# A change to a kernel

A Trainium2 kernel in raw Bass. Each change is traced through the code before it is run; then its result is given, and at the end why.

## The inputs

From the reference program:

~~~python
kernel_name = 'mk_conv_attn_hybrid_d4_conv_nchw256_r4_712b72'
~~~

The reference program's inputs, by name, type and shape:

~~~text
x: float32 [32, 64, 16, 16]
L0_conv_W: float32 [64, 4]
L0_conv_b: float32 [64]
L1_conv_Wq: float32 [64, 64]
L1_conv_bq: float32 [64]
L1_conv_Wkv: float32 [128, 64]
L1_conv_bkv: float32 [128]
L1_conv_Wproj: float32 [64, 64]
L1_conv_bproj: float32 [64]
L1_conv_dwc_w: float32 [8, 1, 5, 5]
L1_conv_dwc_b: float32 [8]
L1_conv_scale_param: float32 [1, 1, 64]
L2_attn_fc_w: float32 [64, 64]
L2_attn_fc_b: float32 [64]
L2_attn_score_w: float32 [64]
L2_ffn_gate_w: float32 [64, 16]
L2_ffn_gate_b: float32 [16]
L2_ffn_w1: float32 [16, 64, 128]
L2_ffn_w2: float32 [16, 64, 128]
L2_ffn_w3: float32 [16, 128, 64]
L3_attn_qkv_w: float32 [64, 1024]
L3_attn_qkv_b: float32 [1024]
L3_attn_lunchbox: float32 [64, 32]
L3_attn_proj_w: float32 [512, 64]
L3_attn_proj_b: float32 [64]
L3_ffn_gate_w: float32 [64, 16]
L3_ffn_gate_b: float32 [16]
L3_ffn_w1: float32 [16, 64, 128]
L3_ffn_w2: float32 [16, 64, 128]
L3_ffn_w3: float32 [16, 128, 64]
~~~

## The kernel

This version passes the check below. Parts that the changes do not touch are left out, as marked.

~~~python
from contextlib import ExitStack
import numpy as np
import concourse.bass as bass
from concourse import mybir
F32 = mybir.dt.float32
F32R = mybir.dt.float32r
ALU = mybir.AluOpType
ACT = mybir.ActivationFunctionType
AX = mybir.AxisListType
B, C, HH, WW = 32, 64, 16, 16
N = HH * WW
P = 128
# ... lines 13 to 31 left out
def stage_norm(nc, sem, A, K, Xc, xn, wqkv, brow, rows2, wproj, rowk, epsv):
    with ExitStack() as st:
        def sb(name, shape, dt=F32):
            return st.enter_context(nc.sbuf_tensor(name, shape, dt))
# ... lines 36 to 57 left out
        scale_in, bias_in, exp_in, exp_out, ln_in, ln_out = (sem("n_" + n) for n in ("sc", "bi", "ei", "eo", "li", "lo"))
# ... lines 59 to 190 left out
def stage_qkv(nc, sem, A, K, xn, wqkv, brow, rows2, rowk, epsv, QKf, V, FM, S):
    with ExitStack() as st:
        def sb(name, shape, dt=F32):
            return st.enter_context(nc.sbuf_tensor(name, shape, dt))
# ... lines 195 to 350 left out
def stage_attend(nc, sem, A, K, Xc, QKf, V, FM, wproj, X, WR, XD, zeros, zeroed, weights_in):
    with ExitStack() as st:
        def sb(name, shape, dt=F32):
            return st.enter_context(nc.sbuf_tensor(name, shape, dt))
# ... lines 355 to 369 left out
        with nc.Block() as block:
            @block.sync
            def _(sp):
# ... lines 373 to 378 left out
                for part in range(PARTS):
# ... lines 380 to 484 left out
class LayerNorm:
# ... lines 486 to 526 left out
    def sum(self, dve, then, g):
        s = self.cols(self.mean, g)
        then(dve.tensor_reduce(s, self.rows(self.X, g), AX.X, ALU.add))
        dve.tensor_scalar(s, s, -1.0 / C, None, ALU.mult).then_inc(self.mean_done, 1)
# ... lines 531 to 546 left out
    def part_vector(self, dve, then, part, more=lambda g: None):
        groups = (2 * part, 2 * part + 1)
        for step in (self.sum, lambda dve, then, g: self.center(dve, g), self.variance, self.normalize):
# ... lines 550 to 553 left out
    def vector(self, dve, then):
        for g in range(G + 3):
            if g < G:
                self.sum(dve, then, g)
# ... lines 558 to 572 left out
def stage_pool(nc, sem, A, K, X, LW):
    with ExitStack() as st:
        def sb(name, shape, dt=F32):
            return st.enter_context(nc.sbuf_tensor(name, shape, dt))
# ... lines 577 to 596 left out
        exp_in, exp_out, a_ready, spread, scanned = (sem("p_" + n) for n in ("xi", "xo", "ar", "sp", "sc"))
# ... lines 598 to 626 left out
                ln.pool(pool)
                pool.wait_ge(a_ready, 1)
                weigh(pool, 1)
                add(pool, 0)
            @block.tensor
            def _(pe):
                pe.wait_ge(loaded, 96)
                pe.transpose(ps[:, 7, 0:C], wf[:].rearrange("p a c -> p (a c)"), K["ident"][0:C, 0:C]).then_inc(w_mm, 1)
                for k in range(Q // 2):
                    pe.wait_ge(normed, k * 2 // QG + 1)
                    if k >= 2:
                        pe.wait_ge(ht_ev, k - 1)
                    for u in range(4):
                        ins = pe.transpose(ps[:, k % 2, u * P:(u + 1) * P], H[:, 2 * k + u // 2, u % 2, :], K["ident"][:])
                    ins.then_inc(ht_mm, 1)
                pe.wait_ge(w_ev, 2)
                for k in range(Q // 2):
                    pe.wait_ge(ht_ev, k + 1)
                    if k >= 2:
                        pe.wait_ge(tanh_done, k - 1)
                    pe.matmul(ps[:, 2 + k % 2, :], wbd[:].rearrange("p b c -> p (b c)"),
                              HT[:, 4 * k:4 * k + 4].rearrange("p a n -> p (a n)"), start=True, stop=True
                              ).then_inc(fc_mm, 1)
                for k in range(2 * Q):
                    pe.wait_ge(tanh_done, k // 4 + 1)
                    ins = pe.matmul(ps[:, 4, 2 * k:2 * k + 2], QT[:, k, :], sw[:], start=True, stop=True)
                ins.then_inc(e_mm, 1)
            @block.scalar
            def _(act):
                ln.scalar(act)
                for k in range(Q // 2):
                    act.wait_ge(ht_mm, k + 1)
                    act.copy(HT[:, 4 * k:4 * k + 4].rearrange("p a n -> p (a n)"), ps[:, k % 2, :]).then_inc(ht_ev, 1)
                for k in range(Q // 2):
                    act.wait_ge(fc_mm, k + 1)
                    act.activation(QT[:, 4 * k:4 * k + 4].rearrange("p a n -> p (a n)"), ps[:, 2 + k % 2, :],
                                   ACT.Tanh, bias=fb[:]).then_inc(tanh_done, 1)
                act.wait_ge(exp_in, 2)
                act.activation(ex[:], dd[:], ACT.Exp).then_inc(exp_out, 1)
                act.wait_ge(a_ready, 1)
                for par in range(2):
                    act.copy(AE[:, par].rearrange("p (c b) -> p c b", b=B),
                             co[:, par, 0:1, :].to_broadcast([P, C, B])).then_inc(spread, 1)
            @block.vector
            def _(dve):
                then = counter(dve, own_v)
                ln.vector(dve, then)
                dve.wait_ge(w_mm, 1)
                dve.wait_ge(zeroed, 2)
                for b2 in range(2):
                    rows = slice(b2 * C, b2 * C + C)
                    dve.tensor_copy(wbd[rows, b2, :], ps[rows, 7, 0:C]).then_inc(w_ev, 1)
                dve.memset(m[:, :, 0:1], -3e38)
                dve.memset(s[:, :, 0:1], 0.0)
                dve.wait_ge(e_mm, 1)
                then(dve.tensor_copy(e[:].rearrange("p a (q b) -> p a q b", b=2),
                                     ps[:, 4, 0:NT].rearrange("p (q a b) -> p a q b", a=2, b=2)))
                for par in range(2):
                    ins = dve.tensor_tensor_scan(m[:, par, 1:B + 1], e[:, par], e[:, par], -3e38, ALU.max, ALU.max)
                then(ins)
                dve.tensor_tensor(dd[:, :, 0, :], m[:, :, 0:B], m[:, :, 1:B + 1], ALU.subtract).then_inc(exp_in, 1)
                dve.tensor_tensor(dd[:, :, 1, :], e[:], m[:, :, 1:B + 1], ALU.subtract).then_inc(exp_in, 1)
                dve.wait_ge(exp_out, 1)
                for par in range(2):
                    ins = dve.tensor_tensor_scan(s[:, par, 1:B + 1], ex[:, par, 0], ex[:, par, 1], 0.0,
                                                 ALU.mult, ALU.add)
                then(ins)
                then(dve.reciprocal(rs[:], s[:, :, 1:B + 1]))
                dve.tensor_tensor(co[:, :, 1, :], ex[:, :, 1, :], rs[:], ALU.mult)
                then(dve.tensor_tensor(co[:, :, 0, :], ex[:, :, 0, :], rs[:], ALU.mult))
                dve.tensor_tensor(co[:, :, 0, :], co[:, :, 0, :], s[:, :, 0:B], ALU.mult).then_inc(a_ready, 1)
                weigh(dve, 0)
                dve.wait_ge(weighed[0], 1)
                for par in range(2):
                    dve.wait_ge(spread, par + 1)
                    dve.wait_ge(weighed[par], 1)
                    dve.tensor_tensor_scan(BH[:, par], AE[:, par], BH[:, par], 0.0, ALU.mult, ALU.add
                                           ).then_inc(scanned, 1)
                add(dve, 1)
BS = 256
# ... lines 707 to 712 stand in the diff
class Mixture:
    def __init__(self, nc, sem, kept, A, K, X, L, WR, XD, YD, GY_last):
        def sb(name, shape, dt=F32):
            return kept.enter_context(nc.sbuf_tensor(L + name, shape, dt))
        self.nc, self.A, self.K, self.X, self.L, self.WR, self.XD, self.YD = nc, A, K, X, L, WR, XD, YD
        self.mx = sb("mx", [P, PARTS, 6, TH])
        self.slot = sb("slot", [P, PARTS, 2, TH], mybir.dt.int32)
        self.owner = sb("owner", [P, PARTS, NU, UNIT], mybir.dt.int32)
        self.gw, self.gb, self.gwr = sb("gw", [P, E]), sb("gb", [P, E]), sb("gwr", [P, 2, E], F32R)
        self.HL = [None] * PARTS
        self.GY = [None] * (PARTS - 1) + [GY_last]
        def sems(*names):
            return [sem(L + n) for n in names]
        self.g_loaded, self.gw_split, self.normed = sems("gl", "gs", "nm")
# ... lines 727 to 734 stand in the diff
            if name in lent:
                return lent[name]
            return st.enter_context(self.nc.sbuf_tensor(self.L + tag + name, shape, dt))
        self.ps = ps
        self.ln.xm = sb("xm", [P, Q // PARTS, 2, 2 * C])[:] if xm is None else xm
        self.ln.sq = sb("sq", [P, 2, QG * 4 * C])[:] if sq is None else sq
        for part in parts:
            self.HL[part] = sb(f"hl{part}", [P, TH, 2, C])
        self.XS = sb("xs", [P, 4, 4 * P], F32R)
        self.lg, self.key, self.one1 = sb("lg", [P, TH, E]), sb("key", [P, TH, E]), sb("one1", [P, TH, E])
        self.tot, self.cum, self.off = sb("tot", [P, E, TH], F32R), sb("cum", [P, E, TH]), sb("off", [P, E, TH])
        self.nbk = sb("nbk", [P, E, TH * P // BS])
        self.blk = sb("blk", [P, 4, E])
        self.own = sb("own", [P, NBLK, E])
        self.ownf = sb("ownf", [P, NBLK])
        self.slotf = sb("slotf", [P, TH])
    def blocks_room(self, st, sem, outlives):
        def sb(name, shape, dt=F32):
            return st.enter_context(self.nc.sbuf_tensor(self.L + name, shape, dt))
        def sems(*names):
            return [sem(self.L + n) for n in names]
        self.GY = [(outlives or st).enter_context(self.nc.sbuf_tensor(f"{self.L}gy{h}", [P, 2, TH, C], F32))
                   for h in range(PARTS - 1)] + self.GY[-1:]
        self.xb = sb("xb", [P, 4, 4, P])
        self.xt = sb("xt", [P, 2, UNIT * BS], F32R)
        self.wr = sb("wr", [P, 4, 2, UNIT, WC], F32R)
        self.gate = sb("gate", [P, 2, UNIT * BS])
        self.hid = sb("hid", [P, 2, UNIT * BS])
        self.hh = sb("hh", [P, 2, UNIT * BS], F32R)
        self.hlo = sb("hlo", [P, 2, UNIT * BS], F32R)
        self.yb = sb("yb", [P, 4, 4 * C])
        self.own_v, = sems("ov")
        self.x_in, self.stored = (sems(*(f"{n}{j}" for j in range(4))) for n in ("xl", "ys"))
        self.turned, self.xt_out, self.up1, self.up2, self.down = sems("bt", "bx", "b1", "b2", "bd")
        self.w_hi, self.w_lo, self.silu, self.prod, self.h_hi, self.h_lo, self.y_out = sems(
            "wh", "wo", "si", "pr", "hh_", "ho", "yo")
    def free(self, eng, sem, part, n, depth):
        if isinstance(n, int) and n < depth:
            if part:
                eng.wait_ge(sem, part * NU)
        else:
            eng.wait_ge(sem, part * NU + n - depth + 1)
    def steps(self, eng, body):
        for n in range(8):
            body(n, n % 4, n // 4)
        last = (NU - 3) // 4
        with eng.Fori(2, last) as i:
            for j in range(4):
                body(i * 4 + j, j, i)
        for n in range(4 * last, NU):
            body(n, n % 4, n // 4)
    def filled(self, part, j, i):
        return 16 * (part * ((NU + 3 - j % 4) // 4) + i + j // 4 + 1)
    def unit_rows(self, t, n):
        rows = t.rearrange("(n b p s) c -> n p b (s c)", b=UNIT, p=P, s=BS // P)
        return rows[bass.ds(n, 1)].rearrange("n p b c -> p (n b) c")
    def load_gate(self, sp):
        for k in range(2):
            sp.dma_start(self.gw[k * C:(k + 1) * C, :], self.A[self.L + "_gate_w"]).then_inc(self.g_loaded, 16)
        sp.dma_start(self.gb[:], self.A[self.L + "_gate_b"].rearrange("(a c) -> a c", a=1).to_broadcast([P, E])
                     ).then_inc(self.g_loaded, 16)
    def sync(self, sp):
        for part in range(PARTS):
            def load(n, j):
                self.free(sp, self.turned, part, n, 4)
                sp.dma_start(self.xb[:, j % 4].rearrange("p (b s) c -> p b (s c)", b=UNIT),
                             self.unit_rows(self.XD[part], n)).then_inc(self.x_in[j % 4], 16)
            def store(n, j):
                sp.wait_ge(self.y_out, part * NU + n + 1)
                sp.dma_start(self.unit_rows(self.YD[part], n), self.yb[:, j % 4].rearrange("p (b c) -> p b c", b=UNIT)
                             ).then_inc(self.stored[j % 4], 16)
            def step(n, j, i):
                peeled = isinstance(n, int)
                if not peeled or n + 4 < NU:
# ... lines 809 to 815 stand in the diff
            store(NU - 1, (NU - 1) % 4)
        for j in range(4):
            sp.wait_ge(self.stored[j], 16 * PARTS * ((NU + 3 - j) // 4))
    def experts(self, engine, part, n):
        owners = self.owner[0:1, part, bass.ds(n, 1)].rearrange("p n b -> p (n b)")
        _, found = self.nc.values_load_multi_w_load_instructions(owners, engines=[engine], min_val=0, max_val=E - 1)
        return [self.WR[:, bass.ds(e, 1)] for e in found]
    def scatter(self, pool, part):
# ... lines 824 to 841 stand in the diff
        for g in (2 * part, 2 * part + 1):
            pe.wait_ge(self.lo, g + 1)
            for k in range(g * KG, (g + 1) * KG):
                if k >= 2:
                    pe.wait_ge(self.tr_ev, k - 1)
                for u in range(4):
                    ins = pe.transpose(ps[:, k % 2, u * P:(u + 1) * P],
                                       self.HL[part][:, (4 * k + u) % TH].rearrange("p a c -> p (a c)"), K["ident"][:])
                ins.then_inc(self.tr_mm, 1)
            pe.wait_ge(self.gw_split, 2)
            for t in range(g * TG, (g + 1) * TG):
                pe.wait_ge(self.tr_ev, t // 4 + 1)
                ins = pe.matmul(ps[:, 2 + t // TG, t % TG * 2 * E:(t % TG + 1) * 2 * E],
                                self.XS[:, t // 4 % 4, t % 4 * P:(t % 4 + 1) * P],
                                self.gwr[:].rearrange("p a e -> p (a e)"), start=True, stop=True)
                if t % 4 == 3:
                    ins.then_inc(self.lg_mm, 1)
        between()
        pe.wait_ge(self.counted, part + 1)
        m = self.tot[:].rearrange("p e t -> p (e t)")
        pe.matmul(ps[:, 6, :], K["upper"][:], m, start=True, stop=True)
        pe.matmul(ps[:, 7, :], K["ones"][:], m, start=True, stop=True).then_inc(self.ranked, 1)
        pe.wait_ge(self.slotted, 2 * part + 2)
    def tensor(self, pe):
        ps, K = self.ps, self.K
        for part in range(PARTS):
            def turn(n, j, i):
                self.free(pe, self.xt_out, part, n, 2)
                pe.wait_ge(self.x_in[j % 4], self.filled(part, j, i))
                for s in range(4):
                    ins = pe.transpose(ps[:, j % 2, s * P:(s + 1) * P], self.xb[:, j % 4, s], K["ident"][:])
                ins.then_inc(self.turned, 1)
            def up(n, j):
                count = part * NU + n + 1
                pe.wait_ge(self.xt_out, count)
                pe.wait_ge(self.w_lo, count)
                self.free(pe, self.silu, part, n, 2)
                x = self.xt[:, j % 2]
                for bank, c0, done in ((2, 0, self.up1), (4, HID, self.up2)):
                    if bank == 4:
                        self.free(pe, self.prod, part, n, 2)
                    for b in range(UNIT):
                        slots = slice(b * BS, (b + 1) * BS)
                        for k in range(2):
                            ins = pe.matmul(ps[:, bank + j % 2, slots], self.wr[:, j % 4, k, b, c0:c0 + HID], x[:, slots],
                                            start=(k == 0), stop=(k == 1))
                    ins.then_inc(done, 1)
            def down(n, j):
                self.free(pe, self.y_out, part, n, 2)
                pe.wait_ge(self.h_lo, part * NU + n + 1)
                for s in range(4):
                    o = ps[:, 6 + j % 2, s * P:(s + 1) * P].rearrange("p (a c) -> p a c", a=2)
                    for k, h in enumerate((self.hh, self.hlo)):
                        ins = pe.matmul(o, h[:, j % 2, s * P:(s + 1) * P], self.wr[:, j % 4, :, s * P // BS, 2 * HID:WC],
                                        start=(k == 0), stop=(k == 1))
                ins.then_inc(self.down, 1)
            def step(n, j, i):
                if not isinstance(n, int) or n + 3 < NU:
                    turn(n + 3, j + 3, i)
                if not isinstance(n, int) or n + 2 < NU:
                    up(n + 2, j + 2)
                down(n, j)
            for n in range(3):
                turn(n, n, 0)
            for n in range(2):
                up(n, n)
            self.steps(pe, step)
    def route_scalar(self, act, part, between=lambda: None):
        ln, ps = self.ln, self.ps
        KG = NT // G // 4
        groups = (2 * part, 2 * part + 1)
        ln.part_scalar(act, part)
        for g in groups:
            act.wait_ge(self.normed, g + 1)
            act.copy(self.HL[part][:, g % 2 * 4 * KG:(g % 2 + 1) * 4 * KG, 0, :].bitcast(F32R), ln.rows(ln.xm, g)
                     ).then_inc(self.hi, 1)
        for k in range(2 * part * KG, 2 * (part + 1) * KG):
            act.wait_ge(self.tr_mm, k + 1)
            if k >= 4:
                act.wait_ge(self.lg_mm, k - 3)
# ... lines 922 to 925 left out
    def scalar(self, act, weights_in):
        ps = self.ps
        act.wait_ge(*weights_in)
        for part in range(PARTS):
# ... lines 930 to 970 left out
    def route_vector(self, dve, then, part, between=lambda: None):
        nc, ln, ps, K, mx = self.nc, self.ln, self.ps, self.K, self.mx
        full = [P, TH, E]
# ... lines 974 to 987 left out
        dve.wait_ge(self.lg_mm, (part + 1) * TH // 4)
# ... lines 989 to 1007 left out
        then(dve.tensor_scalar(m[:, 4], m[:, 3], 1.0, None, ALU.add))
        then(dve.reciprocal(m[:, 4], m[:, 4]))
        then(dve.tensor_tensor(m[:, 5], m[:, 3], m[:, 4], ALU.mult))
        dve.wait_ge(self.ranked, part + 1)
        flat = "p e t -> p (e t)"
        then(dve.tensor_tensor_scan(self.cum[:].rearrange(flat), K["reset"][:], ps[:, 7, :], 0.0,
                                    ALU.mult, ALU.add))
        n_e = self.cum[:, :, TH - 1:TH]
        nb = self.nbk.shape[2]
        then(dve.tensor_tensor(self.nbk[:], n_e.to_broadcast([P, E, nb]),
                               K["fill"][:, 0:nb].unsqueeze(1).to_broadcast([P, E, nb]), ALU.is_gt))
        then(dve.tensor_reduce(blk[:, 0], self.nbk[:], AX.X, ALU.add))
        then(dve.tensor_tensor_scan(blk[:, 1], K["ones"][:, 0:E].bitcast(F32), blk[:, 0], 0.0, ALU.mult, ALU.add))
        then(dve.tensor_tensor(blk[:, 2], blk[:, 1], blk[:, 0], ALU.subtract))
        then(dve.tensor_scalar(blk[:, 3], blk[:, 2], float(BS), None, ALU.mult))
        then(dve.tensor_tensor(self.off[:].rearrange(flat), self.cum[:].rearrange(flat), ps[:, 7, :], ALU.subtract))
        then(dve.tensor_tensor(self.off[:], self.off[:], blk[:, 3].unsqueeze(2).to_broadcast([P, E, TH]), ALU.add))
        then(dve.tensor_tensor(self.off[:].rearrange(flat), self.off[:].rearrange(flat), ps[:, 6, :], ALU.add))
        for k, one in ((0, one1), (1, key)):
            then(dve.tensor_tensor(lg[:], one[:], by_tile(self.off[:]), ALU.mult))
            then(dve.tensor_reduce(self.slotf[:], lg[:], AX.X, ALU.add))
            dve.tensor_copy(self.slot[:, part, k], self.slotf[:]).then_inc(self.slotted, 1)
            dve.wait_ge(self.slotted, 2 * part + k + 1)
        wide_b = [P, NBLK, E]
        then(dve.tensor_tensor(self.own[:], blk[:, 1].unsqueeze(1).to_broadcast(wide_b),
                               K["iota"][:, 0:NBLK].unsqueeze(2).to_broadcast(wide_b), ALU.is_le))
        then(dve.tensor_reduce(self.ownf[:], self.own[:], AX.X, ALU.add))
        then(dve.tensor_scalar(self.ownf[:], self.ownf[:], float(E - 1), None, ALU.min))
        dve.tensor_copy(self.owner[:, part].rearrange("p n b -> p (n b)"), self.ownf[:]).then_inc(self.owned, 1)
    def vector(self, dve, then):
        ps = self.ps
        for part in range(PARTS):
            dve.wait_ge(self.owned, part + 1)
            def weights(n, j):
                w = self.experts(mybir.EngineType.DVE, part, n)
                dve.wait_ge(self.w_hi, part * NU + n + 1)
                for b in range(UNIT):
                    ins = dve.tensor_tensor(self.wr[:, j % 4, 1, b:b + 1], w[b], self.wr[:, j % 4, 0, b:b + 1].bitcast(F32),
                                            ALU.subtract)
                ins.then_inc(self.w_lo, 1)
            def product(n, j):
                dve.wait_ge(self.silu, part * NU + n + 1)
                dve.wait_ge(self.up2, part * NU + n + 1)
                self.free(dve, self.h_lo, part, n, 2)
                dve.tensor_tensor(self.hid[:, j % 2], self.gate[:, j % 2], ps[:, 4 + j % 2, :], ALU.mult
                                  ).then_inc(self.prod, 1)
            def rest(n, j):
                dve.wait_ge(self.h_hi, part * NU + n + 1)
                dve.tensor_tensor(self.hlo[:, j % 2], self.hid[:, j % 2], self.hh[:, j % 2].bitcast(F32),
                                  ALU.subtract).then_inc(self.h_lo, 1)
            def result(n, j, i):
                dve.wait_ge(self.down, part * NU + n + 1)
                if not isinstance(n, int) or n >= 4:
                    dve.wait_ge(self.stored[j % 4], self.filled(part, j, i) - 16)
                elif part:
                    dve.wait_ge(self.stored[j % 4], 16 * ((NU + 3 - j) // 4))
                y = ps[:, 6 + j % 2, :].rearrange("p (s a c) -> p s c a", s=4, a=2)
                dve.tensor_reduce(self.yb[:, j % 4].rearrange("p (s c) -> p s c", c=C), y, AX.X, ALU.add
                                  ).then_inc(self.y_out, 1)
            def step(n, j, i):
                peeled = isinstance(n, int)
                if peeled and n >= 1:
                    result(n - 1, (j + 3) % 4, (n - 1) // 4)
                if not peeled:
                    result(n - 1, (j + 3) % 4, i if j else i - 1)
                if not peeled or n + 3 < NU:
                    weights(n + 3, j + 3)
                if not peeled or n + 2 < NU:
                    product(n + 2, j + 2)
                if not peeled or n + 1 < NU:
                    rest(n + 1, j + 1)
            for n in range(3):
                weights(n, n)
            for n in range(2):
                product(n, n)
            rest(0, 0)
            self.steps(dve, step)
            result(NU - 1, (NU - 1) % 4, (NU - 1) // 4)
    def combine(self, dve, then, part):
        for j in range(4):
# ... lines 1088 to 1094 stand in the diff
            y = self.GY[part][:, k, j * TQ:(j + 1) * TQ]
            share = self.mx[:, part, 4 + k, j * TQ:(j + 1) * TQ].unsqueeze(2).to_broadcast([P, TQ, C])
            then(dve.tensor_tensor(y, y, share, ALU.mult))
            then(dve.tensor_tensor(x, x, y, ALU.add))
def stage_mixture(nc, sem, mix, first, ready, weights_in, outlives=None):
    with ExitStack() as st:
        ps = st.enter_context(nc.psum_tensor(mix.L + "ps", [P, 8, BANK], F32))
        mix.blocks_room(st, sem, outlives)
        mix.routing_room(st, "m", range(first, PARTS), ps[:], xm=mix.GY[0][:, 0].rearrange("p t c -> p (t c)").rearrange(
            "p (q a c) -> p q a c", a=2, c=2 * C),
            own=mix.GY[0][:, 1].rearrange("p t c -> p (t c)")[:, 0:NBLK * E].rearrange("p (n e) -> p n e", e=E))
        with nc.Block() as block:
            @block.sync
            def _(sp):
                if not first:
                    mix.load_gate(sp)
                mix.sync(sp)
            @block.gpsimd
            def _(pool):
                pool.wait_ge(*ready)
                for part in range(first, PARTS):
                    mix.scatter(pool, part)
                for part in range(PARTS - 1):
                    mix.gather(pool, part)
            @block.tensor
            def _(pe):
                for part in range(first, PARTS):
                    mix.route_tensor(pe, part)
                mix.tensor(pe)
            @block.scalar
            def _(act):
                for part in range(first, PARTS):
                    mix.route_scalar(act, part)
                mix.scalar(act, weights_in)
            @block.vector
            def _(dve):
                then = counter(dve, mix.own_v)
                for part in range(first, PARTS):
                    mix.route_vector(dve, then, part, (lambda: None) if part else (lambda: mix.split_gate(dve)))
                mix.vector(dve, then)
                if outlives is None:
                    for part in range(PARTS - 1):
                        mix.combine(dve, then, part)
def load_linear(sp, A, LW, loaded, zeroed):
    for k in range(2):
        rows = slice(k * C, (k + 1) * C)
        sp.dma_start(LW["wraw"][rows].rearrange("p a c -> p (a c)"), A["L3_attn_qkv_w"]).then_inc(loaded, 16)
        bias = A["L3_attn_qkv_b"].rearrange("(s h d) -> s d h", s=2, d=C)
        sp.dma_start(LW["bq"][rows], bias[0], allow_slow_non_contiguous=True).then_inc(loaded, 16)
        sp.dma_start(LW["bv"][rows], bias[1], allow_slow_non_contiguous=True).then_inc(loaded, 16)
        sp.dma_start(LW["lb"][rows], A["L3_attn_lunchbox"]).then_inc(loaded, 16)
    sp.dma_start(LW["praw"][:], A["L3_attn_proj_w"].rearrange("(j p) o -> p j o", p=P)).then_inc(loaded, 16)
    sp.wait_ge(*zeroed)
    sp.dma_start(LW["pbias"][0:C], A["L3_attn_proj_b"].rearrange("(o a) -> o a", a=1)).then_inc(loaded, 16)
    sp.wait_ge(loaded, 160)
def stage_linear(nc, sem, A, K, X, WR, weights_in, LW, mix, mix_next):
    SCALE = 1.0 / 8.0
    BC = 4
    NC3 = B // BC
    KP = NC3 // PARTS
    BP = B // PARTS
    with ExitStack() as st:
        def sb(name, shape, dt=F32):
            return st.enter_context(nc.sbuf_tensor("l_" + name, shape, dt))
        ps = st.enter_context(nc.psum_tensor("l_ps", [P, 8, BANK], F32))
        xn = sb("xn", [P, B // PARTS, 2, C])
        xT = sb("xT", [P, B // PARTS, P])
        sx = sb("sx", [P, B])
        wv = sb("wv", [P, H3, 2, C])
        wq = sb("wq", [P, H3, 2, C])
        pw = sb("pw", [P, 4, 2, C], F32R)
        wraw, praw, pbias, bq, bv, lb = (LW[n] for n in ("wraw", "praw", "pbias", "bq", "bv", "lb"))
        ls = sb("ls", [P, 1])
        gain = sb("gain", [P, H3, B])
        vg = sb("vg", [P, 4, BC * P])
        vh = sb("vh", [P, 2, H3, BC * P], F32R)
        vl = sb("vl", [P, 2, H3, BC * P], F32R)
        oT = sb("oT", [P, 2, BC, 2, H3, 16])
        own_v, normed, w_ready = (sem("l_" + n) for n in ("ov", "nm", "wr"))
        xt_mm, xt_ev, g_mm, sx_ready = (sem("l_" + n) for n in ("xm", "xe", "gm", "sx"))
# ... lines 1175 to 1187 left out
        def lend(t, a, b):
            return t[:, a * TH * E:(a + 1) * TH * E].rearrange("p (x y) -> p x y", x=b)
        vgf, oTf = vg[:].rearrange("p k n -> p (k n)"), oT[:].rearrange("p g b a h m -> p (g b a h m)")
        mix_next.routing_room(st, "l", range(1), ps[:], sq=ln.sq, xs=vh[:, 0, 0:4],
                              **{name: lend(vgf, k, TH) for k, name in enumerate(("lg", "key", "one1"))},
# ... lines 1193 to 1195 left out
        with nc.Block() as block:
# ... lines 1197 to 1201 left out
            def _(pool):
                mix.gather(pool, PARTS - 1)
                mix_next.scatter(pool, 0)
            @block.tensor
            def _(pe):
# ... lines 1207 to 1260 left out
                for part in range(PARTS):
# ... lines 1262 to 1276 left out
            def _(act):
# ... lines 1278 to 1297 left out
                for part in range(PARTS):
# ... lines 1299 to 1308 left out
            def _(dve):
# ... lines 1310 to 1354 left out
                def last_tokens():
                    mix.combine(dve, then, PARTS - 1)
                    ln.part_vector(dve, then, 1)
                for part in range(PARTS):
# ... lines 1359 to 1375 left out
def stage_out(nc, sem, K, X, out, mix):
    with ExitStack() as st:
        ps = st.enter_context(nc.psum_tensor("o_ps", [P, 4, BANK], F32))
        Y = st.enter_context(nc.sbuf_tensor("o_y", [P, Q, N], F32))
        mm, ev, stored, added = (sem("o_" + n) for n in ("mm", "ev", "st", "ad"))
        out_v = out.rearrange("(q b) c y w -> (b c) q (y w)", b=2)
        with nc.Block() as block:
            @block.gpsimd
            def _(pool):
                mix.gather(pool, PARTS - 1)
            @block.tensor
            def _(pe):
                for k in range(Q // 2):
                    if k >= 4:
                        pe.wait_ge(ev, k - 3)
                    pe.wait_ge(added, 4 * (k + 1))
                    for u in range(4):
                        ins = pe.transpose(ps[:, k % 4, u * P:(u + 1) * P], X[:, 2 * k + u // 2, u % 2, :], K["ident"][:])
                    ins.then_inc(mm, 1)
            def move(eng, copy, k):
                eng.wait_ge(mm, k + 1)
                copy(Y[:, 2 * k:2 * k + 2].rearrange("p q (n a) -> p q a n", a=2),
                     ps[:, k % 4, :].rearrange("p (q a n) -> p q a n", q=2, a=2)).then_inc(ev, 1)
            @block.scalar
            def _(act):
                for k in range(Q // 2):
                    move(act, act.copy, k)
            @block.vector
            def _(dve):
                then = counter(dve, added)
                for part in range(PARTS):
                    mix.combine(dve, then, part)
            @block.sync
            def _(sp):
                for k in range(Q // 2):
                    sp.wait_ge(ev, k + 1)
                    sp.dma_start(out_v[:, 2 * k:2 * k + 2, :], Y[:, 2 * k:2 * k + 2, :]).then_inc(stored, 16)
                sp.wait_ge(stored, 16 * (Q // 2))
def build(nc, A, out):
    with ExitStack() as ctx:
        def sb(name, shape, dt=F32):
            return ctx.enter_context(nc.sbuf_tensor(name, shape, dt))
        used = []
        def sem(name):
            used.append(nc.alloc_semaphore(name=name))
            return used[-1]
        def reuse(keep=()):
            nc.clear_and_free_semaphores([s for s in used if s not in keep])
            nc.all_engine_barrier()
            used[:] = keep
        X = sb("X", [P, Q, 2, 2 * C])
        K = {"ident": sb("ident", [P, P]), "iota": sb("iota", [P, NBLK]),
             "fill": sb("fill", [P, TH * P // BS]), "reset": sb("reset", [P, E * TH]),
             "upper": sb("upper", [P, P], F32R), "ones": sb("ones", [P, P], F32R)}
        XD = [nc.dram_tensor(f"blocks_x{h}", (NBLK * BS, P), F32, kind="Internal").ap() for h in range(PARTS)]
        YD = [nc.dram_tensor(f"blocks_y{h}", (NBLK * BS, C), F32, kind="Internal").ap() for h in range(PARTS)]
        zeroed, weights_in = nc.alloc_semaphore(name="zeroed"), nc.alloc_semaphore(name="weights_in")
        with ExitStack() as st:
            def tmp(name, shape, dt=F32):
                return st.enter_context(nc.sbuf_tensor(name, shape, dt))
            Xc = tmp("Xc", [P, Q, N])
            wproj = tmp("wproj", [P, 2, C])
            FM = tmp("FM", [P, Q, 2, 2 * C])
            V = tmp("V", [P, Q, 2, 2 * C + 4])
            QKf = tmp("QKf", [P, Q, 2, 4 * C])
            with ExitStack() as st2:
                xn = st2.enter_context(nc.sbuf_tensor("xn0", [P, Q, N], F32))
                wqkv = st2.enter_context(nc.sbuf_tensor("wqkv", [P, 3, 2, C], F32))
                brow = st2.enter_context(nc.sbuf_tensor("brow", [P, 3, 2, C], F32R))
                rows2 = st2.enter_context(nc.sbuf_tensor("rows2", [P, P], F32R))
                rowk = st2.enter_context(nc.sbuf_tensor("rowk", [KS * WW, HD, 2, 8], F32))
                epsv = st2.enter_context(nc.sbuf_tensor("epsv", [P, C], F32))
                stage_norm(nc, sem, A, K, Xc, xn, wqkv, brow, rows2, wproj, rowk, epsv)
                stage_qkv(nc, sem, A, K, xn, wqkv, brow, rows2, rowk, epsv, QKf, V, FM,
                          S=X[:].rearrange("p (g q) a c -> p g (q a c)", g=2))
            WR = ctx.enter_context(nc.sbuf_tensor("WR", [P, E, WC], F32, side="right"))
            zeros = ctx.enter_context(nc.sbuf_tensor("zeros", [P, 4 * P], F32, side="right"))
            stage_attend(nc, sem, A, K, Xc, QKf, V, FM, wproj, X, WR, XD, zeros, zeroed, weights_in)
        reuse()
        LW = {name: sb("lw_" + name, [P] + shape) for name, shape in (
            ("wraw", [2 * H3, C]), ("praw", [4, C]), ("pbias", [1]), ("bq", [H3]), ("bv", [H3]), ("lb", [32]))}
        stage_pool(nc, sem, A, K, X, LW)
# ... lines 1458 to 1470 stand in the diff
    for r in range(P):
        for j in range(4):
            n = (r % C) * 4 + j
            jj, ii = np.float32(n % WW) / np.float32(WW - 1), np.float32(n // WW) / np.float32(HH - 1)
            pos[:, j, r] = (jj, ii, np.float32(1) - jj, np.float32(1) - ii, 1)
    pairs = np.kron(np.eye(P // 2), np.full((2, 2), 0.5)).astype(np.float32)
    mask = np.kron(np.eye(P // HD), np.ones((HD, HD))).astype(np.float32)
    selx = np.zeros((KS, KS, WW, KS, WW), np.float32)
    for dy in range(KS):
        for ix in range(WW):
            for jx in range(WW):
                if 0 <= jx - ix + KS // 2 < KS:
                    selx[dy, jx - ix + KS // 2, ix, dy, jx] = 1
    sely = np.zeros((KS, WW, 2, 2 * HH - 1, WW // 2), np.float32)
    for dy in range(KS):
        for jx in range(WW):
            sely[dy, jx, jx % 2, dy - KS // 2 + HH - 1, jx // 2] = 1
    return {
        "k_pos": pos, "k_pairs": pairs, "k_mask": mask, "k_ident": np.eye(P, dtype=np.float32),
        "k_selx": selx.reshape(KS * KS, WW, KS * WW), "k_sely": sely.reshape(KS * WW, 2, -1),
        "k_iota": np.tile(np.arange(NBLK, dtype=np.float32), (P, 1)),
        "k_fill": np.tile(np.arange(TH * P // BS, dtype=np.float32) * BS, (P, 1)),
        "k_reset": np.tile((np.arange(E * TH) % TH > 0).astype(np.float32), (P, 1)),
        "k_upper": np.triu(np.ones((P, P), np.float32), 1),
    }
_INS = ['x', 'L0_conv_W', 'L0_conv_b', 'L1_conv_Wq', 'L1_conv_bq', 'L1_conv_Wkv', 'L1_conv_bkv', 'L1_conv_Wproj',
        'L1_conv_bproj', 'L1_conv_dwc_w', 'L1_conv_dwc_b', 'L1_conv_scale_param', 'L2_attn_fc_w', 'L2_attn_fc_b',
        'L2_attn_score_w', 'L2_ffn_gate_w', 'L2_ffn_gate_b', 'L2_ffn_w1', 'L2_ffn_w2', 'L2_ffn_w3', 'L3_attn_qkv_w',
        'L3_attn_qkv_b', 'L3_attn_lunchbox', 'L3_attn_proj_w', 'L3_attn_proj_b', 'L3_ffn_gate_w', 'L3_ffn_gate_b',
        'L3_ffn_w1', 'L3_ffn_w2', 'L3_ffn_w3']
def kernel(**inputs):
    import concourse.bacc as bacc
    from concourse.bass_utils import run_bass_kernel_spmd
    nc = bacc.Bacc("TRN2", target_bir_lowering=False, num_devices=1)
    arrays, A = {}, {}
    for name, a in [(n, inputs[n]) for n in _INS] + list(shape_constants().items()):
        a = np.ascontiguousarray(a)
        arrays[f"in_{name}"] = a
        A[name] = nc.dram_tensor(f"in_{name}", a.shape, mybir.dt.from_np(a.dtype), kind="ExternalInput").ap()
    out = nc.dram_tensor("out_x", (B, C, HH, WW), F32, kind="ExternalOutput").ap()
    build(nc, A, out)
    r = run_bass_kernel_spmd(nc, [arrays], core_ids=[0])
    return r.results[0]["out_x"]
~~~

## The check

Each version is built for the chip and then run in the instruction-level simulator with its race detector on. The run must end, and the outputs must be finite and agree with the reference within bounds. A version can fail by a data race, a semaphore race, a deadlock, NaN or inf, wrong values, a read of memory that it has not written, or a refusal by the build. The simulator fills memory that was never written with NaN and refuses most reads of bytes that still belong to an earlier tile. The race detector takes semaphore waits and drains, with what follows from them, as order. Queue order serves between TensorE's matmuls and transposes, except in the row-tile case below; on another engine it does not order a compute instruction's write after an earlier compute instruction's read, whatever the distance. It also counts as data races, when nothing orders them, two engines on one PSUM bank and 32-partition quadrant, reads included; two matmuls from different row tiles of one tiling mode into one bank and quadrant; and two Pool instructions in which different Q7 cores both read or both write the same 16 partitions, the cores being counted from each operand's start partition. A wait on an engine's compute instruction covers its earlier compute instructions. Most reads of SBUF or PSUM bytes last written under another tensor's name are refused, padding included.

## Change 1, to the kernel above

~~~diff
--- before.py
+++ after.py
@@ -707,6 +707,7 @@
 PARTS = 2
 TH = NT // PARTS
 UNIT = 2
+FLIGHT = 4
 NU = -(-(2 * TH * P // BS + E - 1) // UNIT)
 NBLK = NU * UNIT
 WC = 2 * HID + C
@@ -727,8 +728,8 @@
         self.hi, self.lo, self.tr_mm, self.tr_ev, self.lg_mm, self.exp_in, self.exp_out = sems(
             "hi", "lo", "tm", "te", "lm", "xi", "xo")
         self.counted, self.ranked, self.owned, self.slotted = sems("cn", "rk", "ow", "sl")
-        self.scattered = sems(*(f"sc{h}" for h in range(PARTS)))
-        self.gathered = sems(*(f"ga{j}" for j in range(PARTS * 4)))
+        self.scattered = [sems(*(f"sc{h}{j}" for j in range(FLIGHT))) for h in range(PARTS)]
+        self.gathered = [sems(*(f"ga{h}{j}" for j in range(FLIGHT))) for h in range(PARTS)]
         self.ln = LayerNorm(nc, sem, kept, L, X, plain_norm_out(lambda: self.ln, None), self.normed, room=0, sq=0)
     def routing_room(self, st, tag, parts, ps, xm=None, sq=None, **lent):
         def sb(name, shape, dt=F32):
@@ -809,7 +810,8 @@
                     load(n + 4, j + 4)
                 if not peeled or n >= 1:
                     store(n - 1, j + 3)
-            sp.wait_ge(self.scattered[part], 16 * 2 * TH)
+            for j in range(FLIGHT):
+                sp.wait_ge(self.scattered[part][j], 16 * 2 * TH // FLIGHT)
             for n in range(4):
                 load(n, n)
             self.steps(sp, step)
@@ -824,18 +826,24 @@
         for k in range(2):
             pool.wait_ge(self.slotted, 2 * part + k + 1)
             for t in range(TH):
+                j, i = t % FLIGHT, (k * TH + t) // FLIGHT
+                if i:
+                    pool.wait_ge(self.scattered[part][j], 16 * i)
                 pool.indirect_dma_start(self.XD[part], bass.IndirectOffsetOnAxis(self.slot[:, part, k, t:t + 1], 0),
                                         self.HL[part][:, t].rearrange("p a c -> p (a c)"), None
-                                        ).then_inc(self.scattered[part], 16)
+                                        ).then_inc(self.scattered[part][j], 16)
     def gather(self, pool, part):
         if part < PARTS - 1:
             for j in range(4):
                 pool.wait_ge(self.stored[j], 16 * (part + 1) * ((NU + 3 - j) // 4))
         for t in range(TH):
             for k in range(2):
+                j, i = (2 * t + k) % FLIGHT, (2 * t + k) // FLIGHT
+                if i:
+                    pool.wait_ge(self.gathered[part][j], 16 * i)
                 pool.indirect_dma_start(self.GY[part][:, k, t], None, self.YD[part],
                                         bass.IndirectOffsetOnAxis(self.slot[:, part, k, t:t + 1], 0)
-                                        ).then_inc(self.gathered[part * 4 + t // (TH // 4)], 16)
+                                        ).then_inc(self.gathered[part][j], 16)
     def route_tensor(self, pe, part, between=lambda: None):
         ps, K = self.ps, self.K
         TG, KG = NT // G, NT // G // 4
@@ -1088,7 +1096,8 @@
             self.combine_quarter(dve, then, part, j)
     def combine_quarter(self, dve, then, part, j):
         TQ = TH // 4
-        dve.wait_ge(self.gathered[part * 4 + j], 16 * 2 * TQ)
+        for k in range(FLIGHT):
+            dve.wait_ge(self.gathered[part][k], 16 * (j + 1) * 2 * TQ // FLIGHT)
         t0 = part * TH + j * TQ
         x = self.X[:].rearrange("p q a (b c) -> p (q a b) c", b=2)[:, t0:t0 + TQ]
         for k in range(2):
@@ -1458,13 +1467,13 @@
         GY_last = sb("gy_last", [P, 2, TH, C])
         mix1 = Mixture(nc, sem, ctx, A, K, X, "L2_ffn", WR, XD, YD, GY_last)
         stage_mixture(nc, sem, mix1, 0, (zeroed, 16 * PARTS), (weights_in, 80))
-        reuse(keep=mix1.gathered)
+        reuse(keep=sum(mix1.gathered, []))
         mix2 = Mixture(nc, sem, ctx, A, K, X, "L3_ffn", WR, XD, YD, GY_last)
         kept = list(used)
         stage_linear(nc, sem, A, K, X, WR, weights_in, LW, mix1, mix2)
-        reuse(keep=[s for s in kept if s not in mix1.gathered])
+        reuse(keep=[s for s in kept if s not in sum(mix1.gathered, [])])
         stage_mixture(nc, sem, mix2, 1, (zeroed, 16 * PARTS), (weights_in, 160), outlives=ctx)
-        reuse(keep=mix2.gathered)
+        reuse(keep=sum(mix2.gathered, []))
         stage_out(nc, sem, K, X, out, mix2)
 def shape_constants():
     pos = np.zeros((5, 4, P), np.float32)
~~~

### Trace

**Step 1. The hunks.**
- Constants: adds the module name `FLIGHT = 4`.
- `__init__`: `scattered` goes from 2 semaphores to a 2×4 nested list, and `gathered` from 8 flat to 2×4 nested.
- `sync`: one wait becomes four, each for `16 * 2 * TH // FLIGHT`.
- `scatter`: adds a Pool wait before each DMA with `i` above 0 and selects semaphore `[part][j]`.
- `gather`: does the same, with index `2 * t + k`.
- `combine_quarter`: one wait per quarter becomes four cumulative waits.
- `build`: three `reuse` calls flatten the nested list.

No tensor, bank, shape or DMA address changes.

**Step 2. Sizes.** `X` holds 32·64·256 = 524288 values as `[128, Q, 2, 128]`, so Q = 16. There are 8192 tokens, or 64 tiles of 128. With `PARTS = 2` this gives TH = 32 and TQ = 8. The old `16 * 2 * TH` of 1024 meant 64 DMAs of 16 each, which matches `scatter`'s two loops.

**Step 3. Scatter counts.** `j, i = t % FLIGHT, (k * TH + t) // FLIGHT`.
- k=0, t=0..3: j=0..3, i=0, no wait.
- t=4: j=0, i=1, wait 16; one DMA has been issued on that semaphore.
- t=31: j=3, i=7, wait 112; seven were issued before (t=3,7,…,27).
- k=1, t=0: j=0, i=8, wait 128; eight were issued (t=0,4,…,28). Because 32 is divisible by 4, the step from k=0 to k=1 keeps the sequence.
- k=1, t=31: j=3, i=15, wait 240, after which the semaphore ends at 256.

Could Pool wait on a value nobody has issued yet? Every wait equals the total of DMAs already issued on that semaphore, and those need no further Pool instruction to finish. No cycle arises here.

**Step 4. The reader of scattered data.** `sp.wait_ge(self.scattered[part][j], 16 * 2 * TH // FLIGHT)` gives 1024 // 4 = 256 on each of four semaphores, exactly the final value of step 3. All 64 DMAs into `XD[part]` are thus covered before the first `load`. For part 1 the second index set is used and starts at 0.

**Step 5. Can different increments meet one scatter wait?** The Trainium skill's DMA page says two in-flight DMAs on one semaphore can fill each other's count, since up to sixteen engines finish independently. Here DMA i on semaphore j is issued only after that semaphore reached 16·i, so at most one is in flight on each. Each multiple of 16 therefore names one set of completed DMAs, and the added wait closes the question.

**Step 6. Gather counts.** `j, i = (2 * t + k) % FLIGHT, (2 * t + k) // FLIGHT`.
- t=0: k=0 → j 0; k=1 → j 1; both i=0.
- t=1: j 2 and 3, i=0.
- t=2, k=0: index 4, j 0, i=1, wait 16.
- t=16, k=1: index 33, j 1, i=8, wait 128, with eight issued.
- t=31, k=1: index 63, j 3, i=15, wait 240; final value 256.

The loop order is t outer, k inner, so the index rises by one per DMA. The earlier `for j in range(4)` over `stored` has finished before `j` is reassigned.

**Step 7. Combine.** Quarter j reads `self.GY[part][:, k, j * TQ:(j + 1) * TQ]`, that is t up to 8j+7 for both k, indices up to 16j+15. On each semaphore these are the first 4(j+1) DMAs, needing 64(j+1). The code waits for `16 * (j + 1) * 2 * TQ // FLIGHT` = 256(j+1)//4 = 64(j+1): 64, 128, 192, 256.

Can a later quarter's DMA satisfy an early wait? Under the one-in-flight rule, reaching 64 means the first four on that semaphore landed; anything beyond is only extra. Later gathers write other columns of `GY`, so `tensor_tensor(y, y, ...)` overlaps none of them. The loop name `k` is rebound afterwards by `for k in range(2)`, harmlessly.

**Step 8. Queue neighbours of the new waits.** In `stage_mixture`, Pool runs scatters, then gathers. The part 1 scatter may now start later, but its data comes from `slotted`, and the producers on VectorE do not wait for scatter completion in the printed lines. In `stage_linear`, `mix.gather` precedes `mix_next.scatter`. The gather waits only for its own DMAs, so VectorE's combine is not needed for Pool to get past the gather. `gather` for the last part has no `stored` wait, but the previous stage's `sp` waited for all `stored` before the barrier.

**Step 9. Clears and keeps.**
- After mix1's stage, `scattered` is cleared. `sp` waited 256 on all eight, so all increments precede the barrier.
- `gathered[0]` was waited to 256 by the combine in that stage, and it is kept; `gathered[1]` is still 0.
- After `stage_linear`, `mix1.gathered` is cleared: `last_tokens` defines the combine of part 1, whose last quarter waits 256 on all four. The call is in left-out lines.
- mix2's `scattered[0]` must survive, since its DMAs start in `stage_linear`. `kept` was taken after `mix2` was built and the filter drops only mix1's gathered, so it stays.
- mix2's `gathered` is kept into `stage_out`, which combines both parts; part 0 was gathered in `stage_mixture` with `outlives=ctx`.

`sum(..., [])` yields flat lists, which suit `s not in keep` and `used[:] = keep`.

**Step 10. HL[0] of mix2 across the stage end.** Could scatters still read that room when `stage_linear` closes? At most four are in flight now, where earlier the whole set could be. No wait was removed on that path; which room it occupies is in left-out lines. The change adds order only.

**Step 11. Semaphore number and names.** Each mixture goes from 10 to 16 of these, so two overlapping mixtures add 12 at most. The printed lists come to several tens per stage against the 256 on the core, of which some are reserved. Names `sc00`…`sc13` and `ga00`…`ga13` are distinct, and mixtures differ by prefix L2/L3. A left-out use of `scattered` as a single semaphore would fail; none is printed.

**Step 12. Weighing.** No printed line yields a failure. The riskiest access is VectorE's read of `GY` for an early quarter while later gathers share the same four semaphores. It is closed by `pool.wait_ge(self.gathered[part][j], 16 * i)`, which keeps one DMA per semaphore in flight and makes 64(j+1) exact. The forecast is a pass, with the left-out uses as the residual risk.

Verdict before the run: it passes the check (chance of passing: 90 in 100).

### Result

The version passed the check. It also gave the right result on a Trainium2 chip.

## Why change 1 passed

A near version failed with a semaphore race:

~~~text
SemaphoreRace: Pool (I-2012) waits for semaphore $140 L2_ffnsc0 >= 16, which can be met by Pool (I-2000) (incremented it to 16) and also by Pool (I-2009) (incremented it to 64): on hardware the wait may pass after either.
~~~

From that version to this one (the hunks that bear on the fault; 3 others are left out):

~~~diff
--- before.py
+++ after.py
@@ -729,6 +729,6 @@
             "hi", "lo", "tm", "te", "lm", "xi", "xo")
         self.counted, self.ranked, self.owned, self.slotted = sems("cn", "rk", "ow", "sl")
-        self.scattered = sems(*(f"sc{h}" for h in range(PARTS)))
-        self.gathered = sems(*(f"ga{j}" for j in range(PARTS * 4)))
+        self.scattered = [sems(*(f"sc{h}{j}" for j in range(FLIGHT))) for h in range(PARTS)]
+        self.gathered = [sems(*(f"ga{h}{j}" for j in range(FLIGHT))) for h in range(PARTS)]
         self.ln = LayerNorm(nc, sem, kept, L, X, plain_norm_out(lambda: self.ln, None), self.normed, room=0, sq=0)
     def routing_room(self, st, tag, parts, ps, xm=None, sq=None, **lent):
@@ -826,10 +827,10 @@
             pool.wait_ge(self.slotted, 2 * part + k + 1)
             for t in range(TH):
-                n = k * TH + t
-                if n >= FLIGHT:
-                    pool.wait_ge(self.scattered[part], 16 * (n - FLIGHT + 1))
+                j, i = t % FLIGHT, (k * TH + t) // FLIGHT
+                if i:
+                    pool.wait_ge(self.scattered[part][j], 16 * i)
                 pool.indirect_dma_start(self.XD[part], bass.IndirectOffsetOnAxis(self.slot[:, part, k, t:t + 1], 0),
                                         self.HL[part][:, t].rearrange("p a c -> p (a c)"), None
-                                        ).then_inc(self.scattered[part], 16)
+                                        ).then_inc(self.scattered[part][j], 16)
     def gather(self, pool, part):
         if part < PARTS - 1:
@@ -838,10 +839,10 @@
         for t in range(TH):
             for k in range(2):
-                n = 2 * (t % (TH // 4)) + k
-                if n >= FLIGHT:
-                    pool.wait_ge(self.gathered[part * 4 + t // (TH // 4)], 16 * (n - FLIGHT + 1))
+                j, i = (2 * t + k) % FLIGHT, (2 * t + k) // FLIGHT
+                if i:
+                    pool.wait_ge(self.gathered[part][j], 16 * i)
                 pool.indirect_dma_start(self.GY[part][:, k, t], None, self.YD[part],
                                         bass.IndirectOffsetOnAxis(self.slot[:, part, k, t:t + 1], 0)
-                                        ).then_inc(self.gathered[part * 4 + t // (TH // 4)], 16)
+                                        ).then_inc(self.gathered[part][j], 16)
     def route_tensor(self, pe, part, between=lambda: None):
         ps, K = self.ps, self.K
~~~

The risk lies in throttling DMAs with intermediate counts of a semaphore that several DMAs in flight share. The near version did this: with `n = k * TH + t` and `if n >= FLIGHT`, at n = 4 Pool waited for `16 * (n - FLIGHT + 1)` = 16 on one `self.scattered[part]`, with four DMAs issued. The message shows it: the wait for `L2_ffnsc0 >= 16` can be met by I-2000 (to 16) or by I-2009 (to 64), likely the first and fourth scatters. Its gather lines have the same form; the message names only scatter.

The rule is in the message and on the Trainium skill's DMA page: DMA engines finish independently, so two in-flight DMAs on one semaphore can fill each other's count; one semaphore per in-flight slot avoids this.

Here `j, i = t % FLIGHT, (k * TH + t) // FLIGHT` with `pool.wait_ge(self.scattered[part][j], 16 * i)` holds DMA i on semaphore j until all i earlier ones there have landed. One is in flight, so each multiple of 16 has one meaning. `gather` does likewise, which also makes the intermediate waits in `combine_quarter`, 64(j+1) on each of four semaphores, exact. Before change 1, each waiter took only its semaphore's full total, 1024 or 256, so sharing did no harm.

The trace in hindsight. The forecast was right. Step 5 decided it: it raised the question of different increments meeting one wait and closed it with the added Pool wait; steps 3 and 6 supplied the counts, and step 7 carried the rule to the quarter waits. Recounted: 16 DMAs per semaphore, last Pool wait 240, final value 256, quarter waits 64, 128, 192, 256. Steps 8, 9, 10 and 11 leaned in part on left-out lines: the vector producers, the call of `last_tokens`, the room of `HL[0]`, and other uses of `scattered`. The simulator pass settles for the checker that none of these fails; the right result on the chip is a separate finding. The near version on a chip: not run.

To carry over. When a change limits DMAs in flight by waiting for intermediate semaphore values, look at the DMAs outstanding on that semaphore at each wait: one that the wait does not count, and whose increments are ordered neither after the wait nor after the increments that it counts, can meet it. With one semaphore per slot, recount every consumer's wait as a per-semaphore total.
